# Semaphore counts of the propagation and attention steps rebased to start above zero, with the zero-row and first node-table stores moved into each step sequence

A Trainium2 kernel in raw Bass, reviewed for correctness before it was run.

## The reference

~~~python
import numpy as np
import jax
import jax.numpy as jnp
def _softmax(x, axis=-1):
    return jax.nn.softmax(x, axis=axis)
def _gelu(x):
    return jax.nn.gelu(x, approximate=True)
def _silu(x):
    return jax.nn.silu(x)
def _sigmoid(x):
    return jax.nn.sigmoid(x)
def _layernorm(x, axis=-1, eps=1e-05):
    m = jnp.mean(x, axis=axis, keepdims=True)
    v = jnp.var(x, axis=axis, keepdims=True)
    return (x - m) / jnp.sqrt(v + eps)
def _scatter_add(tgt, idx, src, axis=0):
    return tgt.at[idx].add(src)
def _segment_sum(src, seg, n):
    return jax.ops.segment_sum(src, seg, n)
kernel_name = 'mk_gnn_resnorm_d2_gnn_r8_3687d6'
def setup_inputs(seed: int=0):
    np.random.seed(seed)
    _w = jnp.asarray
    def _rec_inputs():
        import jax
        import jax.numpy as jnp
        _gk = jax.random.key(seed)
        x = -0.000202 + 1 * jax.random.normal(jax.random.fold_in(_gk, 1), (12500, 64), jnp.float32)
        src = jax.random.randint(jax.random.fold_in(_gk, 2), (200000,), 0, 12500, jnp.int32)
        dst = jnp.minimum((12500 * jax.random.uniform(jax.random.fold_in(_gk, 3), (200000,)) ** 2.0).astype(jnp.int32), 99999)
        _o = jnp.argsort(dst, stable=True)
        src = src[_o]
        dst = dst[_o]
        edge_attr_64 = -8.16379e-05 + 0.999858 * jax.random.normal(jax.random.fold_in(_gk, 12), (200000, 64), jnp.float32)
        edge_weight = jax.random.uniform(jax.random.fold_in(_gk, 14), (200000,), jnp.float32, 0.0, 1)
        return (x, src, dst, edge_attr_64, edge_weight)
    x, src, dst, edge_attr_64, edge_weight = _rec_inputs()
    def _L0_gnn_setup():
        import jax, jax.numpy as jnp
        import numpy as np
        N = 12500
        E = 400000
        D = 64
        K = 10
        ALPHA = 0.1
        key = jax.random.key(seed)
        k1, k2, k3, k4 = jax.random.split(key, 4)
        feat = jax.random.normal(k1, (N, D), dtype=jnp.float32)
        src = jax.random.randint(k2, (E,), 0, N, dtype=jnp.int32)
        dst = jax.random.randint(k3, (E,), 0, N, dtype=jnp.int32)
        edge_weight = jax.random.uniform(k4, (E,), dtype=jnp.float32)
        return {'feat': feat, 'edge_weight': edge_weight, 'src': src, 'dst': dst}
    _L0_gnn_all = _L0_gnn_setup()
    _L0_gnn_in = {k: v for k, v in _L0_gnn_all.items() if k in ()}
    del _L0_gnn_all
    def _L1_gnn_setup():
        import jax, jax.numpy as jnp
        import numpy as np
        N = 12500
        NE = 200000
        IN_DIM = 64
        OUT_DIM = 64
        H = 8
        D = OUT_DIM // H
        key = jax.random.key(seed)
        ks = jax.random.split(key, 12)
        s = 1.0 / np.sqrt(IN_DIM)
        x = jax.random.normal(ks[0], (N, IN_DIM), jnp.float32)
        edge_attr = jax.random.normal(ks[1], (NE, IN_DIM), jnp.float32)
        edge_index = jax.random.randint(ks[2], (2, NE), 0, N, dtype=jnp.int32)
        WQ = jax.random.normal(ks[3], (IN_DIM, OUT_DIM), jnp.float32) * s
        WK = jax.random.normal(ks[4], (IN_DIM, OUT_DIM), jnp.float32) * s
        WE = jax.random.normal(ks[5], (IN_DIM, OUT_DIM), jnp.float32) * s
        WV = jax.random.normal(ks[6], (IN_DIM, OUT_DIM), jnp.float32) * s
        bQ = jax.random.normal(ks[7], (OUT_DIM,), jnp.float32) * 0.01
        bK = jax.random.normal(ks[8], (OUT_DIM,), jnp.float32) * 0.01
        bE = jax.random.normal(ks[9], (OUT_DIM,), jnp.float32) * 0.01
        bV = jax.random.normal(ks[10], (OUT_DIM,), jnp.float32) * 0.01
        return {'x': x, 'edge_attr': edge_attr, 'edge_index': edge_index, 'WQ': WQ, 'bQ': bQ, 'WK': WK, 'bK': bK, 'WE': WE, 'bE': bE, 'WV': WV, 'bV': bV}
    _L1_gnn_all = _L1_gnn_setup()
    _L1_gnn_in = {k: v for k, v in _L1_gnn_all.items() if k in ('WQ', 'bQ', 'WK', 'bK', 'WE', 'bE', 'WV', 'bV')}
    del _L1_gnn_all
    return {'x': x, 'src': src, 'dst': dst, 'edge_attr_64': edge_attr_64, 'edge_weight': edge_weight, 'L1_gnn_WQ': _L1_gnn_in['WQ'], 'L1_gnn_bQ': _L1_gnn_in['bQ'], 'L1_gnn_WK': _L1_gnn_in['WK'], 'L1_gnn_bK': _L1_gnn_in['bK'], 'L1_gnn_WE': _L1_gnn_in['WE'], 'L1_gnn_bE': _L1_gnn_in['bE'], 'L1_gnn_WV': _L1_gnn_in['WV'], 'L1_gnn_bV': _L1_gnn_in['bV']}
def reference(x, src, dst, edge_attr_64, edge_weight, L1_gnn_WQ, L1_gnn_bQ, L1_gnn_WK, L1_gnn_bK, L1_gnn_WE, L1_gnn_bE, L1_gnn_WV, L1_gnn_bV):
    import jax
    import jax.numpy as jnp
    def _L0_gnn_ref(feat, edge_weight, src, dst):
        import jax, jax.numpy as jnp
        import numpy as np
        N = 12500
        E = 400000
        D = 64
        K = 10
        ALPHA = 0.1
        n = feat.shape[0]
        loop = jnp.arange(n, dtype=src.dtype)
        s = jnp.concatenate([src, loop])
        d = jnp.concatenate([dst, loop])
        w = jnp.concatenate([edge_weight, jnp.ones((n,), feat.dtype)])
        deg_out = jax.ops.segment_sum(w, s, num_segments=n)
        deg_in = jax.ops.segment_sum(w, d, num_segments=n)
        inv_sqrt_out = jnp.where(deg_out > 0, jax.lax.rsqrt(deg_out), 0.0)
        inv_sqrt_in = jnp.where(deg_in > 0, jax.lax.rsqrt(deg_in), 0.0)
        wn = w * inv_sqrt_out[s] * inv_sqrt_in[d]
        feat_0 = feat
        def step(h, _):
            agg = jax.ops.segment_sum(h[s] * wn[:, None], d, num_segments=n)
            return ((1.0 - ALPHA) * agg + ALPHA * feat_0, None)
        h, _ = jax.lax.scan(step, feat, None, length=K)
        return h
    def _L1_gnn_ref(x, edge_attr, edge_index, WQ, bQ, WK, bK, WE, bE, WV, bV):
        import jax, jax.numpy as jnp
        import numpy as np
        N = 12500
        NE = 200000
        IN_DIM = 64
        OUT_DIM = 64
        H = 8
        D = OUT_DIM // H
        n = x.shape[0]
        Qh = (x @ WQ + bQ).reshape(n, H, D)
        Kh = (x @ WK + bK).reshape(n, H, D)
        Vh = (x @ WV + bV).reshape(n, H, D)
        Eh = (edge_attr @ WE + bE).reshape(-1, H, D)
        src = edge_index[0]
        dst = edge_index[1]
        inv_sqrt_d = jnp.float32(1.0 / np.sqrt(D))
        score = Kh[src] * Qh[dst] * inv_sqrt_d * Eh
        score = jnp.exp(jnp.clip(score.sum(-1, keepdims=True), -5.0, 5.0))
        msg = Vh[src] * score
        wV = jax.ops.segment_sum(msg, dst, num_segments=n)
        return wV.reshape(n, H * D)
    edge_index = jnp.stack([src, dst])
    x = _layernorm(x + _L0_gnn_ref(x, edge_weight, src, dst), axis=-1)
    x = _layernorm(x + _L1_gnn_ref(x, edge_attr_64, edge_index, L1_gnn_WQ, L1_gnn_bQ, L1_gnn_WK, L1_gnn_bK, L1_gnn_WE, L1_gnn_bE, L1_gnn_WV, L1_gnn_bV), axis=-1)
    return x
_drawn_inputs = setup_inputs
def setup_inputs(seed=0):
    import zlib
    import numpy as np
    out = dict(_drawn_inputs(seed))
    spreads = {}
    factors = {'L1_gnn_bQ': 5.164, 'L1_gnn_bK': 5.367, 'L1_gnn_bE': 4.801}
    for name, (base, spread) in spreads.items():
        noise = np.random.default_rng([zlib.crc32(name.encode()), seed]).standard_normal(out[name].shape)
        drawn = base * np.exp(spread * noise) if base else spread * noise
        out[name] = jnp.asarray(drawn.astype(out[name].dtype))
    for name, factor in factors.items():
        out[name] = (out[name] * factor).astype(out[name].dtype)
    return out
~~~

## The kernel before

This version passed the check below.

Parts that the change does not touch are left out, as marked.

~~~python
from contextlib import ExitStack
from types import SimpleNamespace
import concourse.bass as bass
from concourse import mybir
F32 = mybir.dt.float32
BF16 = mybir.dt.bfloat16
I32 = mybir.dt.int32
U32 = mybir.dt.uint32
ALU = mybir.AluOpType
ACT = mybir.ActivationFunctionType
AX = mybir.AxisListType.X
P = 128
STEPS = 10
ALPHA = 0.1
EPS = 1e-5
HEADS = 8
GT = 4
GE = GT * P
CG = 4
CT = CG * GT
CE = CG * GE
NB = 10
POS_DENSE = 27
NODE_DENSE = 40
DENSE_PITCH = 4096
ROUND = 12582912.0
# ... lines 27 to 33 left out
def build(nc, x, src, dst, edge_attr, edge_weight, WQ, bQ, WK, bK, WE, bE, WV, bV, out):
    N, D = x.shape
    E = src.shape[0]
    DH = D // HEADS
    NJ = -(-N // P // (2 * NB)) * 2 * NB
    NP = N // NJ
    assert NP * NJ == N and NP <= P
    assert NJ % (2 * NB) == 0 and D == 64 and DH * HEADS == D
    NT = P * NJ
    NCH = -(-E // CE)
    assert NCH % 2 == 0
    PAIRS = NCH // 2
    EP = NCH * CE
    NQ = EP // GE
    QB = -(-NQ // P)
    NT_TILES = NQ * GT
    WRAP = 2 * CG
    NODE_PAIRS = NJ // (2 * NB)
    NODE_BLOCKS = 2 * NODE_PAIRS
    F_PAIR = POS_DENSE
    DE = F_PAIR * 2 * CE
    DN = NODE_DENSE * NJ
    DQ = DE // GE
    DT = DE // P
    DH8 = DT // 8
    UNIT_J = 5
    D_ITERS = NJ // UNIT_J
    DC = DN // 8
    SLOTS = 5
    assert DC <= 512 and DN % 8 == 0 and D_ITERS < PAIRS - F_PAIR and DT % 16 == 0 and DE < E and DN < DENSE_PITCH - 1
    FAST_PARTS = [(0, STEPS - 1), (STEPS - 1, 1)]
    ALL_PARTS = [(0, 5), (5, STEPS - 6), (STEPS - 1, 1)]
    for first_pair, parts in ((F_PAIR, FAST_PARTS), (0, ALL_PARTS)):
        assert all(n * (PAIRS - first_pair) * 16 * CT < 65536 for _, n in parts)
    ZERO_ROW = EP
    QF = E // GE
    REST = E - QF * GE
    node_rows = nc.dram_tensor("node_rows", [NT, D], F32).ap()
    edge_rows = nc.dram_tensor("edge_rows", [EP + P, D], F32).ap()
    late_rows = nc.dram_tensor("late_rows", [EP - DE + P, D], F32).ap()
    same_rows = nc.dram_tensor("same_rows", [(NQ + WRAP) * GE], BF16).ap()
    dense = nc.dram_tensor("dense", [P * NJ * DENSE_PITCH, 1], F32).ap()
    dense_rows = nc.dram_tensor("dense_rows", [DN, D], F32).ap()
    attr_rows = nc.dram_tensor("attr_rows", [EP, D], F32).ap()
    kv_rows = nc.dram_tensor("kv_rows", [NT, 2 * D], F32).ap()
    q_rows = nc.dram_tensor("q_rows", [NT, D], F32).ap()
# ... lines 80 to 82 left out
    q_rows_v = q_rows.rearrange("(p j) f -> p j f", j=NJ)
    def sum_rows(F):
        return late_rows if F else edge_rows
    def by_group(rows):
        return rows[0:rows.shape[0] - P, :].rearrange("(g p u) f -> p g (u f)", p=P, u=GT)
    attr_rows_v = attr_rows.rearrange("(g p u) f -> p g (u f)", p=P, u=GT)
    with ExitStack() as ctx:
        def sb(name, shape, dt=F32):
            return ctx.enter_context(nc.sbuf_tensor(name, shape, dt))
        def sem(name):
            return ctx.enter_context(nc.semaphore(name))
# ... lines 94 to 156 left out
        HOT = 2 * P + 3 * NJ
        HB = 4
# ... lines 159 to 168 left out
        x1_ps_all = ctx.enter_context(nc.psum_tensor("banks", [P, 8, GE], F32))
# ... lines 170 to 207 left out
        def edge_sems(name, parts):
            names = ("staged end_staged scaled_done fwd_done scan_done back_done out_copied node_done node_stored "
                     "vec_first vec_node u_staged dense_done acc_done sum_copied turned out_turned dense_stored dense_loaded restarted").split()
            S = SimpleNamespace(**{n: sem(f"{n}_{name}") for n in names})
# ... lines 212 to 216 left out
        S_DENSE = edge_sems("dense", len(FAST_PARTS))
        S_ALL = edge_sems("all", len(ALL_PARTS))
        S_ATT = edge_sems("att", 1)
# ... lines 220 to 244 left out
        FREE_G = 2 * CG
        FREE_F = 2
        FREE_R = SLOTS
        FREE_B = 2
# ... lines 249 to 255 left out
        def _(sp):
# ... lines 257 to 270 left out
            sp.dma_start(w_kvq[0:D, 2 * D:3 * D], WQ).then_inc(loaded_w, 16)
            sp.dma_start(w_e[0:D, :], WE).then_inc(loaded_w, 16)
            for b, to in ((bK, w_kvq[D:D + 1, 0:D]), (bV, w_kvq[D:D + 1, D:2 * D]), (bQ, w_kvq[D:D + 1, 2 * D:3 * D]), (bE, w_e[D:D + 1, :])):
                sp.dma_start(to, b.rearrange("(p f) -> p f", p=1)).then_inc(loaded_w, 16)
            sp.wait_ge(blank_ready, 1)
            DZ = 20
            for j0 in range(0, NJ, DZ):
                sp.dma_start(dense_v[:, j0:j0 + DZ, :].rearrange("p j (s c) -> p (j s) c", s=2),
                             blank.unsqueeze(1).broadcast_to([P, 2 * DZ, DENSE_PITCH // 2])).then_inc(dense_cleared, 16)
            sp.wait_ge(consts, 1)
            sp.dma_start(edge_rows[EP:EP + P, :], zeros[:, 0:D]).then_inc(zero_row, 16)
            sp.dma_start(late_rows[EP - DE:EP - DE + P, :], zeros[:, 0:D]).then_inc(zero_row, 16)
            sp.wait_ge(same_nat_ready, 1)
            full = (QB - 1) * P
            sp.dma_start(same_rows[0:full * GE].rearrange("(r p i) -> p r i", p=P, i=GE), same_nat[:, 0:QB - 1, :]).then_inc(same_stored, 16)
            sp.dma_start(same_rows[full * GE:NQ * GE].rearrange("(p i) -> p i", i=GE), same_nat[0:NQ - full, QB - 1, :]).then_inc(same_stored, 16)
            sp.wait_ge(cleared, 2)
            for p0, p1 in ((0, 112), (112, NP)):
                sp.dma_start(x_sb[p0:p1, :], x[p0 * NJ:p1 * NJ, :].rearrange("(p j) f -> p (j f)", j=NJ)).then_inc(loaded_x, 16)
            sp.wait_ge(nat_T_all, 1)
            with sp.Fori(0, DH8 // 2) as i:
                for b in range(2):
                    sp.wait_ge(row_used, i * 2 + b + 1)
                    at = bass.ds(i * (16 * P) + b * 8 * P, 8 * P)
                    for a, of in enumerate((src, dst)):
                        sp.dma_start(row_in[:, b, a, :].bitcast(I32), of[at].partition_broadcast(P)).then_inc(row_loaded[b], 16)
                    sp.dma_start(row_in[:, b, 2, :], edge_weight[at].partition_broadcast(P)).then_inc(row_loaded[b], 16)
            sp.wait_ge(node_init, 1)
            sp.dma_start(node_rows_v, u_sb[:, :]).then_inc(first_stored, 16)
            def load_same(S, b, at):
                sp.dma_start(same[:, b, :], same_rows[at].partition_broadcast(D)).then_inc(S.same_ready[b], 16)
            def edge_chunk(S, F, q, i, b):
                c = q * 2 + b
                sp.wait_ge(S.scan_done, c * CG + CG + FREE_F)
                load_same(S, b, bass.ds(i * (2 * CE) + (2 * F + b + 2) * CE, CE))
                sp.wait_ge(S.out_copied, c * CG + CG + FREE_B)
                sp.dma_start(by_group(sum_rows(F))[:, bass.ds(i * (2 * CG) + b * CG, CG), :],
                             rows_out[:, b, :, :].rearrange("p (g u) f -> p g (u f)", u=GT)).then_inc(S.rows_stored[b], 16)
            def load_unit(S, k, i, n):
                half, jj = n // UNIT_J, n % UNIT_J
                sp.wait_ge(S.dense_done, (k * D_ITERS + i) * (2 * UNIT_J) + n + 1)
                col = dense_v[:, bass.ds(i * UNIT_J + jj, 1), 0:DN].rearrange("p j (t s c) -> p j t s c", t=2, s=2)[:, 0, :, half, :]
                sp.dma_start(ring[:, jj, :, :], col).then_inc(S.ring_ready[jj], 16)
            def first_marks(S, F):
                sp.dma_start(same_rows[NQ * GE:(NQ + WRAP) * GE].rearrange("(p i) -> p i", i=GE),
                             same_rows[F * 2 * CE:(F + 1) * 2 * CE].rearrange("(p i) -> p i", i=GE)).then_inc(S.restarted, 16)
                sp.wait_ge(S.restarted, 16)
                sp.dma_start(same_rows[NQ * GE:NQ * GE + 1].rearrange("(p i) -> p i", i=1), zeros[0:1, 0:1].bitcast(BF16)[:, 0:1]).then_inc(S.restarted, 16)
                sp.wait_ge(S.restarted, 32)
                for b in range(2):
                    load_same(S, b, slice((NQ + b * CG) * GE, (NQ + (b + 1) * CG) * GE))
            def store_steps(S, F, parts, dense_way):
                n_pairs = PAIRS - F
                first_marks(S, F)
                for k0, n_steps in parts:
                    with sp.Fori(0, n_steps) as kk:
                        k = kk + k0
                        if dense_way:
                            def pair(i, ahead):
                                for b in range(2):
                                    for n in range(UNIT_J):
                                        if b == 0:
                                            load_unit(S, k, i, UNIT_J + n)
                                        elif ahead:
                                            load_unit(S, k, i + 1, n)
                                    edge_chunk(S, F, k * n_pairs + i, i, b)
                            for n in range(UNIT_J):
                                load_unit(S, k, 0, n)
                            with sp.Fori(0, D_ITERS - 1) as i:
                                pair(i, True)
                            pair(D_ITERS - 1, False)
                            sp.wait_ge(S.out_turned, (k + 1) * 5)
                            for t in range(2):
                                sp.dma_start(dense_rows[t * DN // 2:(t + 1) * DN // 2, :].rearrange("(a j) f -> j a f", j=NJ),
                                             dense_out[0:NJ, :, t, :]).then_inc(S.dense_stored, 16)
                            sp.wait_ge(S.dense_stored, (k + 1) * 32)
                            sp.dma_start(dense_n[0:NODE_DENSE, :], dense_rows.rearrange("(p j) f -> p (j f)", j=NJ)).then_inc(S.dense_loaded, 16)
                            with sp.Fori(D_ITERS, n_pairs) as i:
                                for b in range(2):
                                    edge_chunk(S, F, k * n_pairs + i, i, b)
                        else:
                            with sp.Fori(0, n_pairs) as i:
                                for b in range(2):
                                    edge_chunk(S, F, k * n_pairs + i, i, b)
                        with sp.Fori(0, NODE_PAIRS) as j:
                            for b in range(2):
                                n = (k * NODE_PAIRS + j) * 2 + b
                                sp.wait_ge(S.node_done, n + 1 + 2)
                                cols = bass.ds((j * 2 + b) * (NB * D), NB * D)
                                sp.dma_start(node_rows_v[:, cols], u_sb[:, cols]).then_inc(S.node_stored, 16)
                for b in range(2):
                    sp.wait_ge(S.same_ready[b], 16 * (1 + STEPS * n_pairs))
            way = choose(sp)
            with sp.If_eq(way, 0):
# ... lines 365 to 369 left out
                    n = j * 2 + b
                    sp.wait_ge(kvq_copied, n + 1)
                    sp.dma_start(kv_rows_v[:, bass.ds(n * NB, NB), :], kvq_out[:, b, :, 0:2 * D]).then_inc(kvq_stored[b], 16)
                    sp.dma_start(q_rows_v[:, bass.ds(n * NB, NB), :], kvq_out[:, b, :, 2 * D:3 * D]).then_inc(kvq_stored[b], 16)
            for b in range(2):
                sp.wait_ge(kvq_stored[b], 32 * NODE_PAIRS)
            sp.wait_ge(attr_copied, 16 * (2 + (EP - E) // 64))
            for b in range(2):
                load_same(S_ATT, b, slice(b * CE, (b + 1) * CE))
            for b in range(2):
                sp.dma_start(attr_in[:, b, :, :].rearrange("p (g u) f -> p g (u f)", u=GT),
                             attr_rows_v[:, b * CG:(b + 1) * CG, :]).then_inc(attr_loaded[b], 16)
            def attr_load(i, b):
                sp.wait_ge(attrT_done, (i * 2 + b + 1) * CG + 2)
                sp.dma_start(attr_in[:, b, :, :].rearrange("p (g u) f -> p g (u f)", u=GT),
                             attr_rows_v[:, bass.ds(i * (2 * CG) + (b + 2) * CG, CG), :]).then_inc(attr_loaded[b], 16)
            with sp.Fori(0, PAIRS - 1) as i:
                for b in range(2):
                    attr_load(i, b)
                    edge_chunk(S_ATT, 0, i, i, b)
            for b in range(2):
                edge_chunk(S_ATT, 0, PAIRS - 1, PAIRS - 1, b)
            sp.wait_ge(y_done, 1)
            for p0, p1 in ((0, 112), (112, NP)):
                sp.dma_start(out[p0 * NJ:p1 * NJ, :].rearrange("(p j) f -> p (j f)", j=NJ), h_sb[p0:p1, :]).then_inc(y_stored, 16)
            sp.wait_ge(y_stored, 32)
            for b in range(2):
                sp.wait_ge(S_ATT.same_ready[b], 16 * (1 + PAIRS))
        @block.gpsimd
        def _(pool):
            g = nc.gpsimd
            pool.memset(zeros[:, :], 0.0).then_inc(consts, 1)
            pool.memset(ident[:, :], 0.0)
            pool.memset(lower[:, :], 1.0)
            pool.memset(earlier[:, :], 1.0)
            pool.iota(iota_p[:, :], pattern=[[1, P]], base=0, channel_multiplier=0, allow_small_or_imprecise_dtypes=True)
            pool.iota(iota_j[:, :], pattern=[[1, NJ]], base=0, channel_multiplier=0, allow_small_or_imprecise_dtypes=True)
            pool.memset(ones[:, :], 1.0).then_inc(consts, 1)
            pool.wait_ge(consts, 2)
            pool.affine_select(out=ident[:, :], in_=ident[:, :], compare_op=ALU.not_equal, fill=1.0, base=0,
                               pattern=[[-1, P]], channel_multiplier=1)
            pool.affine_select(out=lower[:, :], in_=lower[:, :], compare_op=ALU.is_gt, fill=0.0, base=0,
                               pattern=[[1, P]], channel_multiplier=-1)
            pool.affine_select(out=earlier[:, :], in_=earlier[:, :], compare_op=ALU.is_gt, fill=0.0, base=0,
                               pattern=[[-1, P]], channel_multiplier=1).then_inc(consts, 1)
            pool.wait_ge(dense_cleared, 16 * 5)
            with pool.Fori(0, DH8 // 2) as i:
                for b in range(2):
                    h = i * 2 + b
                    wait_count(pool, add_ready, h + 1)
                    for t in range(8):
                        g.indirect_dma_start(out=dense, out_offset=bass.IndirectOffsetOnAxis(ap=add_idx[:, b, t:t + 1].bitcast(U32), axis=0),
                                             in_=add_w[:, b, t:t + 1], in_offset=None, compute_op=ALU.add).then_inc(added, 16)
                        wait_count(pool, added, h * (8 * 16) + (t + 1) * 16)
                    pool.sem_inc(add_used, 1)
            def gather_ends(S, k, F):
                for b in range(2):
                    wait_count(pool, S.rows_stored[b], (k + 1) * (16 * (PAIRS - F)))
                with pool.Fori(0, NODE_PAIRS) as j:
                    for b in range(2):
                        n = (k * NODE_PAIRS + j) * 2 + b
                        wait_count(pool, S.end_staged, n + 1)
                        wait_count(pool, S.node_done, n + 1)
                        for t in range(NB):
                            g.indirect_dma_start(out=ends_in[:, b, t, :], out_offset=None, in_=sum_rows(F),
                                                 in_offset=bass.IndirectOffsetOnAxis(ap=end_st[:, b, t:t + 1].bitcast(U32), axis=0)).then_inc(S.ends_gathered[b], 16)
            def gather_steps(S, F, parts):
                n_pairs = PAIRS - F
                for part, (k0, n_steps) in enumerate(parts):
                    with pool.Fori(0, n_steps) as kk:
                        k = kk + k0
                        if k0 > 0:
                            wait_count(pool, S.node_stored, k * (16 * NODE_BLOCKS))
                        else:
                            wait_count(pool, S.node_stored, k * (16 * NODE_BLOCKS))
                        with pool.Fori(0, n_pairs) as i:
                            for b in range(2):
                                c = (k * n_pairs + i) * 2 + b
                                wait_count(pool, S.staged, c + 1)
                                wait_count(pool, S.scaled_done, c * CG + CG)
                                for t in range(CT):
                                    g.indirect_dma_start(out=rows_in[:, b, t, :], out_offset=None, in_=node_rows,
                                                         in_offset=bass.IndirectOffsetOnAxis(ap=src_st[:, b, t:t + 1].bitcast(U32), axis=0)).then_inc(S.gathered[part][b], 16)
                        gather_ends(S, k, F)
            pool.wait_ge(first_stored, 16)
            pool.wait_ge(zero_row, 32)
            way = choose(pool)
            with pool.If_eq(way, 0):
                gather_steps(S_DENSE, F_PAIR, FAST_PARTS)
            with pool.Else():
                gather_steps(S_ALL, 0, ALL_PARTS)
            for b in range(2):
                pool.wait_ge(kvq_stored[b], 32 * NODE_PAIRS)
            with pool.Fori(0, PAIRS) as i:
                for b in range(2):
                    c = i * 2 + b
                    wait_count(pool, S_ATT.staged, c + 1)
                    wait_count(pool, kv_used, (c + 1) * CG)
                    for t in range(CT):
                        g.indirect_dma_start(out=kv_in[:, b, t, :], out_offset=None, in_=kv_rows,
                                             in_offset=bass.IndirectOffsetOnAxis(ap=src_st[:, b, t:t + 1].bitcast(U32), axis=0)).then_inc(S_ATT.gathered[0][b], 16)
                        g.indirect_dma_start(out=rows_in[:, b, t, :], out_offset=None, in_=q_rows,
                                             in_offset=bass.IndirectOffsetOnAxis(ap=dst_st[:, b, t:t + 1].bitcast(U32), axis=0)).then_inc(S_ATT.gathered[0][b], 16)
            gather_ends(S_ATT, 0, 0)
        @block.scalar
        def _(act):
            act.wait_ge(root_in, 1)
            nc.scalar.activation(deg_t[:, 0:2, :], deg[:, 0:2, :], ACT.Sqrt).then_inc(root_done, 1)
            act.wait_ge(node_init, 1)
            half = E // 32 * 16
            act.dma_start(attr_rows[0:half, :].rearrange("(a b) f -> a (b f)", a=16), edge_attr[0:half, :].rearrange("(a b) f -> a (b f)", a=16)).then_inc(attr_copied, 16)
            act.dma_start(attr_rows[half:E, :].rearrange("(a b) f -> a (b f)", a=16), edge_attr[half:E, :].rearrange("(a b) f -> a (b f)", a=16)).then_inc(attr_copied, 16)
            for r0 in range(E, EP, 64):
                act.dma_start(attr_rows[r0:r0 + 64, :], zeros[0:64, 0:D]).then_inc(attr_copied, 16)
            def copy_out(S, q, b, g):
                G = (q * 2 + b) * CG + g
                act.wait_ge(S.back_done, G + 1 + FREE_G)
                nc.scalar.activation(rows_out[:, b, g * GT:(g + 1) * GT, :], back[:, g % 2, 0:GT * D].rearrange("p (t f) -> p t f", f=D), ACT.Copy).then_inc(S.out_copied, 1)
            def scale_steps(S, F, parts, dense_way):
                n_pairs = PAIRS - F
                act.sem_inc(S.scaled_done, FREE_G)
                act.sem_inc(S.out_copied, FREE_B)
                for part, (k0, n_steps) in enumerate(parts):
                    with act.Fori(0, n_steps) as kk:
                        k = kk + k0
                        def pair(i, with_dense):
                            q = k * n_pairs + i
                            if with_dense:
                                act.wait_ge(S.dense_done, (k * D_ITERS + i) * (2 * UNIT_J) + FREE_R)
                                nc.scalar.activation(u_st[:, :], u_sb[:, bass.ds(i * (UNIT_J * D), UNIT_J * D)], ACT.Copy).then_inc(S.u_staged, 1)
                            for b in range(2):
                                act.wait_ge(S.gathered[part][b], (kk * n_pairs + i + 1) * (16 * CT))
                                act.wait_ge(S.fwd_done, (q * 2 + b) * CG + CG)
                                for g in range(CG):
                                    for t in range(g * GT, (g + 1) * GT):
                                        last = nc.scalar.activation(scaled[:, b, t, :], rows_in[:, b, t, :], ACT.Copy, scale=w_st[:, b, t:t + 1])
                                    last.then_inc(S.scaled_done, 1)
                                act.wait_ge(S.rows_stored[b], q * 16)
                                for g in range(CG):
                                    copy_out(S, q, b, g)
                        if dense_way:
                            wait_count(act, S.node_done, k * NODE_BLOCKS + 2)
                            with act.Fori(0, D_ITERS) as i:
                                pair(i, True)
                            act.wait_ge(S.acc_done, k + 1)
                            nc.scalar.activation(dense_sum.rearrange("p (b c) -> p b c", b=4), fwd[:, :, 0:DC], ACT.Copy).then_inc(S.sum_copied, 1)
                            for r in range(5):
                                act.wait_ge(S.turned, k * 5 + r + 1)
                                nc.scalar.activation(dense_out[0:NJ, r * 4:(r + 1) * 4, :, :].rearrange("p a t f -> p (a t f)"), fwd[0:NJ, r % 4, :], ACT.Copy).then_inc(S.out_turned, 1)
                            with act.Fori(D_ITERS, n_pairs) as i:
                                pair(i, False)
                        else:
                            with act.Fori(0, n_pairs) as i:
                                pair(i, False)
# ... lines 524 to 536 left out
            def attr_copy(G, g):
                act.wait_ge(attrT_done, G + 1 + 2)
                act.wait_ge(eproj_done, G + 1)
                nc.scalar.activation(attrT[0:D, g % 2, :], fwd[0:D, g % 2, :], ACT.Copy).then_inc(attrT_copied, 1)
            act.sem_inc(S_ATT.out_copied, FREE_B)
            with act.Fori(0, PAIRS) as i:
                q = i
                attr_copy(i * (2 * CG), 0)
                for g in range(2 * CG):
                    G = i * (2 * CG) + g
                    if g + 1 < 2 * CG:
                        attr_copy(G + 1, g + 1)
                    act.wait_ge(clipped, G + 1)
                    nc.scalar.activation(score[:, g % 2, :, :], score[:, g % 2, :, :], ACT.Exp).then_inc(exp_done, 1)
                    if g % CG == 0:
                        act.wait_ge(S_ATT.rows_stored[g // CG], i * 16)
                    copy_out(S_ATT, q, g // CG, g % CG)
            act.wait_ge(root_in, 3)
            nc.scalar.activation(stat[:, 0, :], stat[:, 1, :], ACT.Sqrt).then_inc(root_done, 1)
        @block.vector
        def _(dve):
            v = nc.vector
            link = Chain(dve, vec_pre)
            dve.sem_inc(row_used, 2)
            v.memset(blank, 0.0).then_inc(blank_ready, 1)
# ... lines 562 to 574 left out
            DR = DQ - P
# ... lines 576 to 584 left out
            for a, to in ((0, src_pf), (1, dst_pf), (2, w_p[:, 0:NT_TILES])):
                to_v = to.rearrange("p (q u) -> p u q", u=GT)
                for r in range(QB):
                    rows = min(P, NQ - r * P)
                    dve.wait_ge(nat_T, n + 1)
                    link(v.tensor_copy(to_v[:, :, r * P:r * P + rows], fwd[:, n % 4, :].rearrange("p (u q) -> p u q", u=GT)[:, :, 0:rows]))
                    dve.sem_inc(nat_T_used, 1)
                    n += 1
# ... lines 593 to 645 left out
            HOT_ITERS = NT_TILES // (8 * HB)
# ... lines 647 to 702 left out
            def scan(S, q, b, g, bank):
                G = (q * 2 + b) * CG + g
# ... lines 705 to 714 left out
            def sum_steps(S, F, parts, dense_way):
                n_pairs = PAIRS - F
                per_block = 5 if dense_way else 4
                if dense_way:
                    link = Chain(dve, S.vec_first)
                    end_f, late = deg[:, 2, :], deg_t[:, 2, :]
                    link(v.tensor_copy(end_f, end_idx[:, 0:NJ]))
                    link(v.tensor_scalar(late, end_f, float(DE), None, ALU.is_ge))
                    link(v.tensor_scalar(end_f, end_f, float(-ZERO_ROW), None, ALU.add))
                    link(v.tensor_tensor(end_f, end_f, late, ALU.mult))
                    link(v.tensor_scalar(end_idx[:, 0:NJ], end_f, float(ZERO_ROW - DE), None, ALU.add))
                    link(v.tensor_copy(end_idx[:, NJ:NJ + 2 * NB], end_idx[:, 0:2 * NB]))
                stage_first(S, F)
                for k0, n_steps in parts:
                    final = k0 == STEPS - 1
                    with dve.Fori(0, n_steps) as kk:
                        k = kk + k0
                        with dve.Fori(0, n_pairs) as i:
                            for b in range(2):
# ... lines 734 to 738 left out
                        with dve.Fori(0, NODE_PAIRS) as j:
                            for b in range(2):
# ... lines 741 to 746 left out
                                e2 = e3.rearrange("p j f -> p (j f)")
                                step(v.tensor_tensor(e2, e2, u_sb[:, cols], ALU.add))
                                if dense_way:
                                    ed = e2[0:NODE_DENSE]
                                    step(v.tensor_tensor(ed, ed, dense_n[0:NODE_DENSE, cols], ALU.add))
                                step(v.tensor_tensor(e3, e3, inv_in9[:, nodes].unsqueeze(2).broadcast_to([P, NB, D]), ALU.mult))
                                if final:
                                    step(v.scalar_tensor_tensor(u_sb[:, cols], x_sb[:, cols], ALPHA, e2, ALU.mult, ALU.add))
                                    step(v.tensor_copy(e2[:, 0:1], e2[:, 0:1]))
                                else:
                                    step(v.scalar_tensor_tensor(e2, x_sb[:, cols], ALPHA, e2, ALU.mult, ALU.add))
                                    step(v.tensor_tensor(u_sb[:, cols].rearrange("p (j f) -> p j f", f=D), e3, inv_out[:, nodes].unsqueeze(2).broadcast_to([P, NB, D]), ALU.mult))
                                dve.sem_inc(S.node_done, 1)
                                v.tensor_copy(end_st[:, b, :], end_idx[:, bass.ds((j * 2 + b + 2) * NB, NB)]).then_inc(S.end_staged, 1)
                dve.wait_ge(S.node_stored, STEPS * (16 * NODE_BLOCKS))
            way = choose(dve)
            with dve.If_eq(way, 0):
                sum_steps(S_DENSE, F_PAIR, FAST_PARTS, True)
            with dve.Else():
                sum_steps(S_ALL, 0, ALL_PARTS, False)
            norm = Chain(dve, vec_ln)
            def layernorm(o, s, t, nth):
                s3, t3, o3 = (z[:, :].rearrange("p (j f) -> p j f", f=D) for z in (s, t, o))
                norm(v.tensor_reduce(stat[:, 0, :], s3, AX, ALU.add))
# ... lines 771 to 780 left out
            norm(v.tensor_copy(end_idx[:, NJ:NJ + 2 * NB], end_idx[:, 0:2 * NB]))
            norm(v.tensor_tensor(h_sb[:, :], u_sb[:, :], x_sb[:, :], ALU.add))
            layernorm(x_sb, h_sb, tmp, 2)
            v.memset(u_sb[D:D + 1, :], 1.0).then_inc(ones_row, 1)
            with dve.Fori(0, NODE_PAIRS) as j:
                for b in range(2):
# ... lines 787 to 796 left out
            isd = float(1.0 / float(DH) ** 0.5)
            stage_first(S_ATT, 0)
            EC = 6
            with dve.Fori(0, PAIRS) as i:
                q = i
                for b in range(2):
                    dve.wait_ge(S_ATT.gathered[0][b], (i + 1) * (32 * CT))
                    for g in range(CG):
                        Gl = (i * 2 + b) * CG + g
# ... lines 806 to 817 left out
                        dve.wait_ge(exp_done, Gl + 1)
                        dve.wait_ge(S_ATT.fwd_done, Gl + FREE_G - 3)
                        edge(v.tensor_tensor(msg[:, g, :, :].rearrange("p t (h d) -> p t h d", d=DH), v4.rearrange("p t (h d) -> p t h d", d=DH),
                                             s4.unsqueeze(3).broadcast_to([P, GT, HEADS, DH]), ALU.mult))
# ... lines 822 to 824 left out
            with dve.Fori(0, NODE_PAIRS) as j:
                for b in range(2):
                    dve.wait_ge(S_ATT.ends_gathered[b], (j + 1) * (16 * NB))
                    cols = bass.ds((j * 2 + b) * (NB * D), NB * D)
                    v.tensor_tensor(h_sb[:, cols], ends_in[:, b, :, :].rearrange("p j f -> p (j f)"), x_sb[:, cols], ALU.add).then_inc(S_ATT.node_done, 1)
                    v.tensor_copy(end_st[:, b, :], end_idx[:, bass.ds((j * 2 + b + 2) * NB, NB)]).then_inc(S_ATT.end_staged, 1)
            dve.wait_ge(S_ATT.node_done, 2 + NODE_BLOCKS)
            layernorm(h_sb, h_sb, tmp, 3)
            dve.sem_inc(y_done, 1)
        @block.tensor
        def _(pe):
# ... lines 836 to 843 left out
            pe.sem_inc(kv_used, FREE_G)
            pe.wait_ge(consts, 3)
            pe.wait_ge(bad_ready, 1)
            nc.tensor.matmul(back[0:1, 0, 0:1], bad[:, 0:1], ones[:, 0:1], start=True, stop=True).then_inc(bad_summed, 1)
# ... lines 848 to 869 left out
            nc.tensor.matmul(back[:, 0, 0:2 * NJ], zeros[:, 0:P], zeros[:, 0:2 * NJ], start=False, stop=True)
            nc.tensor.matmul(back[:, 1, 0:NJ], zeros[:, 0:P], zeros[:, 0:NJ], start=False, stop=True).then_inc(counted, 1)
            pe.wait_ge(totals_ready, 1)
            nc.tensor.matmul(proj[:, 0, 0:1], lower[:, :], first[:, 0:1], start=True, stop=True).then_inc(offsets_ready, 1)
            def turn_back(S, q, b, g):
                G = (q * 2 + b) * CG + g
# ... lines 876 to 880 left out
            def clear_sums(first_of, last_of):
                for bank in range(4):
                    for t in range(2):
                        last = nc.tensor.matmul(fwd[t * D:(t + 1) * D, bank, 0:DC], zeros[:, 0:D], zeros[:, 0:DC], start=first_of, stop=last_of, tile_position=(0, t * D))
                return last
            def multiply_unit(S, k, i, n):
                half, jj = n // UNIT_J, n % UNIT_J
                wait_count(pe, S.ring_ready[jj], (k * D_ITERS + i) * 32 + (half + 1) * 16)
                for gg in range(2):
                    for t in range(2):
                        last = nc.tensor.matmul(fwd[t * D:(t + 1) * D, half * 2 + gg, 0:DC], u_st[:, jj * D:(jj + 1) * D],
                                                ring[:, jj, t, gg * DC:(gg + 1) * DC], start=False, stop=False, tile_position=(0, t * D))
                last.then_inc(S.dense_done, 1)
            def turn_steps(S, F, parts, dense_way):
                n_pairs = PAIRS - F
                for k0, n_steps in parts:
                    with pe.Fori(0, n_steps) as kk:
                        k = kk + k0
                        def pair(i, with_dense):
                            q = k * n_pairs + i
# ... lines 901 to 903 left out
                            for b in range(2):
                                for g in range(CG):
                                    G = (q * 2 + b) * CG + g
# ... lines 907 to 910 left out
                                    last.then_inc(S.fwd_done, 1)
                                    if with_dense:
                                        for _ in range(1 + (g == CG - 1)):
                                            multiply_unit(S, k, i, n)
                                            n += 1
                                    if g > 0:
                                        turn_back(S, q, b, g - 1)
                                turn_back(S, q, b, CG - 1)
                        if dense_way:
                            wait_count(pe, S.out_turned, k * 5)
                            clear_sums(True, False)
                            with pe.Fori(0, D_ITERS) as i:
                                pair(i, True)
                            clear_sums(False, True).then_inc(S.acc_done, 1)
                            wait_count(pe, S.sum_copied, k + 1)
                            for r in range(5):
                                if r >= 4:
                                    wait_count(pe, S.out_turned, k * 5 + r - 3)
                                for a in range(4):
                                    at = (r * 4 + a) * NJ
                                    last = nc.tensor.transpose(fwd[0:NJ, r % 4, a * P:(a + 1) * P], dense_sum[:, at:at + NJ], ident[:, :])
                                last.then_inc(S.turned, 1)
                            with pe.Fori(D_ITERS, n_pairs) as i:
                                pair(i, False)
                        else:
                            with pe.Fori(0, n_pairs) as i:
                                pair(i, False)
# ... lines 938 to 967 left out
            with pe.Fori(0, PAIRS) as i:
                q = i
                attr(i * (2 * CG), 0)
                for g in range(2 * CG):
# ... lines 972 to 975 left out
                    for u in range(GT):
                        last = nc.tensor.transpose(fwd[0:D, 2 + g % 2, u::GT], msg[:, g % CG, u, :], ident[:, :])
                    last.then_inc(S_ATT.fwd_done, 1)
                    turn_back(S_ATT, q, g // CG, g % CG)
_INS = ['x', 'src', 'dst', 'edge_attr_64', 'edge_weight', 'L1_gnn_WQ', 'L1_gnn_bQ', 'L1_gnn_WK', 'L1_gnn_bK',
        'L1_gnn_WE', 'L1_gnn_bE', 'L1_gnn_WV', 'L1_gnn_bV']
_OUTS = [((12500, 64), 'float32')]
def kernel(**inputs):
# ... lines 984 to 989 left out
    for name in _INS:
        a = _np.ascontiguousarray(inputs[name])
        arrays[f"in_{name}_dram"] = a
        args.append(nc.dram_tensor(f"in_{name}_dram", a.shape, _mybir.dt.from_np(a.dtype), kind="ExternalInput").ap())
    for i, (shape, dtype) in enumerate(_OUTS):
        dt = _mybir.dt.from_np(_np.dtype(dtype))
        args.append(nc.dram_tensor(f"out_{i}_dram", shape, dt, kind="ExternalOutput").ap())
# ... lines 997 to 1001 left out
~~~

## The change

The change makes every wait inside the step loops name a count above zero on its first trip. The stores of the zero rows now feed `rows_stored`, and the first store of `u_sb` into `node_rows` feeds `node_stored`. ACT gives `out_turned` one opening increment. Every wait on these three semaphores moves up by 16 or 1 to match, and the separate waits on `first_stored` and `zero_row` go away.

~~~diff
--- before.py
+++ after.py
@@ -276,11 +276,8 @@
             DZ = 20
             for j0 in range(0, NJ, DZ):
                 sp.dma_start(dense_v[:, j0:j0 + DZ, :].rearrange("p j (s c) -> p (j s) c", s=2),
                              blank.unsqueeze(1).broadcast_to([P, 2 * DZ, DENSE_PITCH // 2])).then_inc(dense_cleared, 16)
-            sp.wait_ge(consts, 1)
-            sp.dma_start(edge_rows[EP:EP + P, :], zeros[:, 0:D]).then_inc(zero_row, 16)
-            sp.dma_start(late_rows[EP - DE:EP - DE + P, :], zeros[:, 0:D]).then_inc(zero_row, 16)
             sp.wait_ge(same_nat_ready, 1)
             full = (QB - 1) * P
             sp.dma_start(same_rows[0:full * GE].rearrange("(r p i) -> p r i", p=P, i=GE), same_nat[:, 0:QB - 1, :]).then_inc(same_stored, 16)
             sp.dma_start(same_rows[full * GE:NQ * GE].rearrange("(p i) -> p i", i=GE), same_nat[0:NQ - full, QB - 1, :]).then_inc(same_stored, 16)
@@ -294,10 +291,13 @@
                     at = bass.ds(i * (16 * P) + b * 8 * P, 8 * P)
                     for a, of in enumerate((src, dst)):
                         sp.dma_start(row_in[:, b, a, :].bitcast(I32), of[at].partition_broadcast(P)).then_inc(row_loaded[b], 16)
                     sp.dma_start(row_in[:, b, 2, :], edge_weight[at].partition_broadcast(P)).then_inc(row_loaded[b], 16)
-            sp.wait_ge(node_init, 1)
-            sp.dma_start(node_rows_v, u_sb[:, :]).then_inc(first_stored, 16)
+            def zero_ends(S, F):
+                rows, half = sum_rows(F), P // 2
+                end = rows.shape[0] - P
+                for b in range(2):
+                    sp.dma_start(rows[end + b * half:end + (b + 1) * half, :], zeros[0:half, 0:D]).then_inc(S.rows_stored[b], 16)
             def load_same(S, b, at):
                 sp.dma_start(same[:, b, :], same_rows[at].partition_broadcast(D)).then_inc(S.same_ready[b], 16)
             def edge_chunk(S, F, q, i, b):
                 c = q * 2 + b
@@ -321,8 +321,11 @@
                     load_same(S, b, slice((NQ + b * CG) * GE, (NQ + (b + 1) * CG) * GE))
             def store_steps(S, F, parts, dense_way):
                 n_pairs = PAIRS - F
                 first_marks(S, F)
+                zero_ends(S, F)
+                sp.wait_ge(node_init, 1)
+                sp.dma_start(node_rows_v, u_sb[:, :]).then_inc(S.node_stored, 16)
                 for k0, n_steps in parts:
                     with sp.Fori(0, n_steps) as kk:
                         k = kk + k0
                         if dense_way:
@@ -338,9 +341,9 @@
                                 load_unit(S, k, 0, n)
                             with sp.Fori(0, D_ITERS - 1) as i:
                                 pair(i, True)
                             pair(D_ITERS - 1, False)
-                            sp.wait_ge(S.out_turned, (k + 1) * 5)
+                            sp.wait_ge(S.out_turned, (k + 1) * 5 + 1)
                             for t in range(2):
                                 sp.dma_start(dense_rows[t * DN // 2:(t + 1) * DN // 2, :].rearrange("(a j) f -> j a f", j=NJ),
                                              dense_out[0:NJ, :, t, :]).then_inc(S.dense_stored, 16)
                             sp.wait_ge(S.dense_stored, (k + 1) * 32)
@@ -375,8 +378,9 @@
                 sp.wait_ge(kvq_stored[b], 32 * NODE_PAIRS)
             sp.wait_ge(attr_copied, 16 * (2 + (EP - E) // 64))
             for b in range(2):
                 load_same(S_ATT, b, slice(b * CE, (b + 1) * CE))
+            zero_ends(S_ATT, 0)
             for b in range(2):
                 sp.dma_start(attr_in[:, b, :, :].rearrange("p (g u) f -> p g (u f)", u=GT),
                              attr_rows_v[:, b * CG:(b + 1) * CG, :]).then_inc(attr_loaded[b], 16)
             def attr_load(i, b):
@@ -423,9 +427,9 @@
                         wait_count(pool, added, h * (8 * 16) + (t + 1) * 16)
                     pool.sem_inc(add_used, 1)
             def gather_ends(S, k, F):
                 for b in range(2):
-                    wait_count(pool, S.rows_stored[b], (k + 1) * (16 * (PAIRS - F)))
+                    wait_count(pool, S.rows_stored[b], (k + 1) * (16 * (PAIRS - F)) + 16)
                 with pool.Fori(0, NODE_PAIRS) as j:
                     for b in range(2):
                         n = (k * NODE_PAIRS + j) * 2 + b
                         wait_count(pool, S.end_staged, n + 1)
@@ -437,12 +441,9 @@
                 n_pairs = PAIRS - F
                 for part, (k0, n_steps) in enumerate(parts):
                     with pool.Fori(0, n_steps) as kk:
                         k = kk + k0
-                        if k0 > 0:
-                            wait_count(pool, S.node_stored, k * (16 * NODE_BLOCKS))
-                        else:
-                            wait_count(pool, S.node_stored, k * (16 * NODE_BLOCKS))
+                        wait_count(pool, S.node_stored, k * (16 * NODE_BLOCKS) + 16)
                         with pool.Fori(0, n_pairs) as i:
                             for b in range(2):
                                 c = (k * n_pairs + i) * 2 + b
                                 wait_count(pool, S.staged, c + 1)
@@ -450,10 +451,8 @@
                                 for t in range(CT):
                                     g.indirect_dma_start(out=rows_in[:, b, t, :], out_offset=None, in_=node_rows,
                                                          in_offset=bass.IndirectOffsetOnAxis(ap=src_st[:, b, t:t + 1].bitcast(U32), axis=0)).then_inc(S.gathered[part][b], 16)
                         gather_ends(S, k, F)
-            pool.wait_ge(first_stored, 16)
-            pool.wait_ge(zero_row, 32)
             way = choose(pool)
             with pool.If_eq(way, 0):
                 gather_steps(S_DENSE, F_PAIR, FAST_PARTS)
             with pool.Else():
@@ -488,8 +487,9 @@
             def scale_steps(S, F, parts, dense_way):
                 n_pairs = PAIRS - F
                 act.sem_inc(S.scaled_done, FREE_G)
                 act.sem_inc(S.out_copied, FREE_B)
+                act.sem_inc(S.out_turned, 1)
                 for part, (k0, n_steps) in enumerate(parts):
                     with act.Fori(0, n_steps) as kk:
                         k = kk + k0
                         def pair(i, with_dense):
@@ -503,9 +503,9 @@
                                 for g in range(CG):
                                     for t in range(g * GT, (g + 1) * GT):
                                         last = nc.scalar.activation(scaled[:, b, t, :], rows_in[:, b, t, :], ACT.Copy, scale=w_st[:, b, t:t + 1])
                                     last.then_inc(S.scaled_done, 1)
-                                act.wait_ge(S.rows_stored[b], q * 16)
+                                act.wait_ge(S.rows_stored[b], q * 16 + 16)
                                 for g in range(CG):
                                     copy_out(S, q, b, g)
                         if dense_way:
                             wait_count(act, S.node_done, k * NODE_BLOCKS + 2)
@@ -548,9 +548,9 @@
                         attr_copy(G + 1, g + 1)
                     act.wait_ge(clipped, G + 1)
                     nc.scalar.activation(score[:, g % 2, :, :], score[:, g % 2, :, :], ACT.Exp).then_inc(exp_done, 1)
                     if g % CG == 0:
-                        act.wait_ge(S_ATT.rows_stored[g // CG], i * 16)
+                        act.wait_ge(S_ATT.rows_stored[g // CG], i * 16 + 16)
                     copy_out(S_ATT, q, g // CG, g % CG)
             act.wait_ge(root_in, 3)
             nc.scalar.activation(stat[:, 0, :], stat[:, 1, :], ACT.Sqrt).then_inc(root_done, 1)
         @block.vector
@@ -757,9 +757,9 @@
                                     step(v.scalar_tensor_tensor(e2, x_sb[:, cols], ALPHA, e2, ALU.mult, ALU.add))
                                     step(v.tensor_tensor(u_sb[:, cols].rearrange("p (j f) -> p j f", f=D), e3, inv_out[:, nodes].unsqueeze(2).broadcast_to([P, NB, D]), ALU.mult))
                                 dve.sem_inc(S.node_done, 1)
                                 v.tensor_copy(end_st[:, b, :], end_idx[:, bass.ds((j * 2 + b + 2) * NB, NB)]).then_inc(S.end_staged, 1)
-                dve.wait_ge(S.node_stored, STEPS * (16 * NODE_BLOCKS))
+                dve.wait_ge(S.node_stored, STEPS * (16 * NODE_BLOCKS) + 16)
             way = choose(dve)
             with dve.If_eq(way, 0):
                 sum_steps(S_DENSE, F_PAIR, FAST_PARTS, True)
             with dve.Else():
@@ -916,17 +916,17 @@
                                     if g > 0:
                                         turn_back(S, q, b, g - 1)
                                 turn_back(S, q, b, CG - 1)
                         if dense_way:
-                            wait_count(pe, S.out_turned, k * 5)
+                            wait_count(pe, S.out_turned, k * 5 + 1)
                             clear_sums(True, False)
                             with pe.Fori(0, D_ITERS) as i:
                                 pair(i, True)
                             clear_sums(False, True).then_inc(S.acc_done, 1)
                             wait_count(pe, S.sum_copied, k + 1)
                             for r in range(5):
                                 if r >= 4:
-                                    wait_count(pe, S.out_turned, k * 5 + r - 3)
+                                    wait_count(pe, S.out_turned, k * 5 + r - 2)
                                 for a in range(4):
                                     at = (r * 4 + a) * NJ
                                     last = nc.tensor.transpose(fwd[0:NJ, r % 4, a * P:(a + 1) * P], dense_sum[:, at:at + NJ], ident[:, :])
                                 last.then_inc(S.turned, 1)
~~~

## The check

The check is the build for the chip, then a run in the instruction-level simulator with its race detector on. The run must end, and the outputs must be finite and agree with the reference within bounds. The ways it can end:

A. it passes
B. a data race: two accesses to the same memory (SBUF, PSUM or DRAM) that nothing orders, a PSUM bank conflict among them
C. a semaphore race: a wait that different increments can meet, or an increment or clear that is not ordered with a wait and can change what the wait sees
D. deadlock or hang: instructions wait on each other for ever, whether the build finds the cycle, the simulator stops, or the run times out
E. NaN or inf turns up in an output or on the way
F. wrong values: finite, but they differ from the reference by more than the check allows
G. a read of memory that was never written or still holds another tile's data, or an access out of bounds
H. the build refuses the kernel: no space, an operand or instruction that the hardware rules do not allow, or a check of the builder such as low-precision accumulation
I. the chip stops the program with an error

## The review, before the run

**Sizes.** NJ = 100, NODE_BLOCKS = 10, CE = 2048, NCH = 98, PAIRS = 49. The dense way has n_pairs = 22.

**`rows_stored[b]`.** `zero_ends` adds 16 to each b, and each `edge_chunk` adds 16.
- ACT waits `q * 16 + 16` before refilling `rows_out[:, b]`: the zero store plus q earlier chunk stores. This is right.
- At q = 0, only the zero store can meet that wait. The first chunk store waits for `S.out_copied` at `CG + FREE_B`, and those copies follow ACT's wait.
- For b = 1, the count `2 * CG + FREE_B` includes b = 1 copies, so the same argument holds.
- `gather_ends` waits `(k + 1) * (16 * (PAIRS - F)) + 16` on both b, so both halves of the zero rows have landed before the gather.
- The attention wait `i * 16 + 16` matches. `zero_ends(S_ATT, 0)` is issued before any `edge_chunk(S_ATT, ...)`.
- The largest count is 10·49·16 + 16 = 7856.

**Zero rows.** The two halves cover `end` to `end + 128`. `end` is EP for `edge_rows` and EP − DE for `late_rows`. On the dense way `edge_rows` is first used in attention, where it is zeroed. On the other way it is zeroed a second time. SP gets there only after `kvq_stored`, which follows DVE's use of the earlier gathers.

**`node_stored`.** The initial store adds 16 and each step adds 160.
- Pool waits `k * 160 + 16`: 16 at k = 0, 176 at k = 1.
- Step k's block stores wait on `node_done`, which needs gathers issued after Pool's wait. They cannot fill that count early.
- DVE's final wait is 1616 = 16 + 1600.
- DVE overwrites `u_sb` only after `ends_gathered`, downstream of Pool's wait, so the initial DMA has finished reading it.

**`out_turned`.** The opening increment is 1 and each step adds 5.
- SP waits `(k + 1) * 5 + 1`.
- PE waits `k * 5 + 1` before `clear_sums`.
- At r = 4 PE waits `k * 5 + 2`, the first copy of this step, which frees bank 0.
- The activations that increment it wait on `turned`, so they cannot replace the opening increment. On the other way it is never waited on.

**Deadlock.** PE at k = 0 now waits for ACT to enter `scale_steps`. Before that, ACT's visible waits are on DVE (`root_in`, `node_init`), not on PE's step loop. SP issues `zero_ends` without needing ACT's copies. Pool's code is fully shown and no longer names `first_stored` or `zero_row`. No cycle appears.

**Removed `sp.wait_ge(consts, 1)`.** SP still reads `zeros` in `first_marks` and `zero_ends`. SP passes `nat_T_all` first, and the PE transposes behind it follow `pe.wait_ge(consts, 3)`. The memset is ordered through that path.

**Least trusted place: the position of `sp.wait_ge(node_init, 1)`.** It used to stand before `choose(sp)` and `first_marks`; now both come earlier.
- `first_marks` reads `same_rows`, whose stores increment `same_stored`. No visible SP line waits on that semaphore. The Trainium skill's page "DMA: Bandwidth & Descriptors" says that sharing a queue does not order a DMA behind an earlier one's writes.
- Another engine may relay the wait. If DVE does so before the row phase, the order survives through `cleared`, `nat_T_all` or `row_used`.
- `load_same` also writes `same` earlier, which matters only if that buffer overlays preprocessing scratch.
- After the row loop SP has seen `row_used` = 108, that is, 106 chunks finished by DVE plus the opening 2, so most of the preprocessing is ordered.
- The first `ring` load, the reads of `dense` and the store of `u_sb` still follow `node_init`.

Shapes, dtypes and arithmetic do not change. No new uninitialised read appears.

Chances: A 0.73, B 0.14, C 0.04, D 0.05, E 0.01, F 0.01, G 0.01, H 0.01, I 0.00.

Forecast: A

## The result

The version passed the check.

## Which parts matter

Each of these was run through the same check:

- the change without its part at lines 325 to 342 (from `for k0, n_steps in parts:`) of the kernel before: failed with a data race ("RaceCondition: Single-core race (core 0) / WRITE(big) without proper synchronization with prior op READ(big) which is PE instruction #3172, but this WRITE is only synchronized with PE instructions through #3171. The current op is SDMA packets on HWDGE queue of SP (qSPDynamicHW) engines 0,1,2,3,4,5,6,7,8,9,10,11,12,13,14,15 (#359 on engine 0). / Prior Instruction I-7574 :  PE Matmult out=[dt.float32@banks_set+2048:[[4096, 128], [1, 200]]] in=[dt.float32@big_set+128:[[12800, 128], [1, 200]], dt.float32@big_set:[[12800, 128], [1, 128]]] start_tensor_calc=Fa")
- the change without its part at lines 761 to 928 (from `dve.wait_ge(S.node_stored, STEPS * (16 * NODE_BLOCKS))`) of the kernel before: failed with a data race ("PsumBankConflict: PSUM bank conflict (core 0): Activation READ(banks) and the earlier PE WRITE(banks) both use PSUM bank 0, partitions 0-31, and nothing orders them: the earlier instruction is PE instruction #5306 and engine Activation is only synchronized with PE instructions through #5290. Two engines may not access one 2048-byte PSUM bank within the same 32-partition quadrant at the same time, reads included and whether or not their bytes overlap (here partitions 0-99 on PE and 0-99 on Activation): the bank is one single-ported RAM per partition and t")

## Why

The change moves three counters up by a constant, so every wait on them has to be checked for the same shift. It also moves SP's `node_init` wait later. One run with a part left out shows a wait that needs its shift, another most likely shows what the `node_init` wait orders, and the rest is covered by counting.

**`out_turned` on PE.** `act.sem_inc(S.out_turned, 1)` opens the counter at 1, and each dense step adds 5 copies. On turn r = 4, PE writes bank `r % 4` = 0 of `fwd` again and waits `k * 5 + r - 2`, which is 5k + 2. That value needs the opening 1, the 5k copies of earlier steps and this step's r = 0 copy, the one that reads bank 0.

The run without the part at lines 761 to 928 kept ACT's opening increment but left PE at `k * 5 + r - 3`, which is 5k + 1. The opening increment and the earlier steps meet that wait, so the r = 0 copy no longer holds PE back. The tool reported a bank 0 conflict between an Activation read and a PE write, on partitions 0-99 for both, which fits NJ = 100. The PE write is #5306 and Activation was synchronised through #5290. The difference of 16 is four turns of four transposes, if only transposes are counted: the end of turn 0 against the end of turn 4.

That part also holds PE's `k * 5 + 1` before `clear_sums` and DVE's final `+ 16`. The run does not test them separately.

**`node_init` on SP.** The run without the part at lines 325 to 342 lost `zero_ends(S, F)`, `sp.wait_ge(node_init, 1)`, the first store of `u_sb`, and SP's `+ 1` on `out_turned`. It failed first on an SP DMA writing `big` while PE matmul #3172 may still read it. The matmul's output is 200 columns at offset 2048 of `banks`. Its width is that of `back[:, 0, 0:2 * NJ]` in the counting phase.

The lost `node_init` wait is the likely cause. In the full version, `first_marks` already runs before that wait and passes. The next SP write into SBUF on the dense way is `load_unit` into `ring`. That `ring` lies in `big` is inferred, since its allocation is left out. `row_used` alone does not order it: SP was synchronised with PE only through #3171.

SP's `(k + 1) * 5 + 1` is held by counting. With the old number, SP could read `dense_out` before the fifth copy of the step had landed (the run above kept the old number but stopped before this wait mattered).

**`rows_stored[b]`.** The zero store gives 16 to each b. ACT waits `q * 16 + 16`, and `gather_ends` waits for all chunk stores plus 16. Leaving ACT at `q * 16` would let it refill `rows_out[:, b]` while the latest store may still read it (not run). No chunk store can stand in for the zero store, because `edge_chunk` waits on copies that follow ACT's wait.

**`node_stored`.** Pool waits 160k + 16, and DVE ends at 1616. The step stores need `node_done`, which needs gathers issued after Pool's wait, so they cannot supply the first 16.

**Not settled.** The order between the `same_stored` DMAs and the read of `same_rows` in `first_marks` is on no printed line, though the race detector raised nothing. The second failing run shows that the dense way is taken. No run shown exercises `S_ALL`.

## On a chip

No run on a chip is shown. The Trainium skill's page "DMA: Bandwidth & Descriptors" says that two DMAs in flight on one semaphore can fill a wait early; by the code, `zero_ends` and the first `u_sb` store are each waited to their full count before another DMA joins that semaphore. For inputs that take the `S_ALL` way, nothing shown settles the result.

## The review in hindsight

The forecast was right. The deciding step was counting each raised wait against its increments. "At r = 4 PE waits `k * 5 + 2`, the first copy of this step, which frees bank 0" is the spot where the run with the older PE number failed.

The review also named the position of `sp.wait_ge(node_init, 1)` as the least trusted place. It closed it with "The first `ring` load, the reads of `dense` and the store of `u_sb` still follow `node_init`". The other failing run bears out that something behind that wait depends on it.

The review weighed mostly the reads of `same_rows` and the writes of `same`, which run before the wait and passed. It mentioned "overlays preprocessing scratch" only for `same`; the failing run's write to `big` suggests that `ring` overlays such scratch, which the kept `node_init` wait makes safe here.

## What to carry to other kernels

When an opening increment is meant to rebase a semaphore, and not to grant free slots as `FREE_G` does on `scaled_done`, list every wait on it across all engines and check that each has moved by the same amount. A wait left at the old number can let the opening increment stand in for the last real event, and in the run with PE's old numbers that became a PSUM bank conflict. When a wait on an early phase is moved later in an engine's stream, look at which DMAs now run before it and which after. It may be the only thing that orders a write into scratch that the early phase still reads.
